# A change to a kernel

A Trainium2 kernel in raw Bass. Each change is traced through the code before it is run; then its result is given, and at the end why.

## The inputs

From the reference program:

~~~python
kernel_name = 'mk_flamingo_gated_d2_seqx_r8_46c3a9'
~~~

The reference program's inputs, by name, type and shape:

~~~text
x: float32 [16, 128, 256]
ctx_2048: float32 [16, 128, 256]
mask_Bx1x2048_fk1: float32 [16, 1, 256]
g_xattn: float32 [2]
g_ffn: float32 [2]
L0_xattn_Wq: float32 [128, 128]
L0_xattn_bq: float32 [128]
L0_xattn_Wk: float32 [128, 128]
L0_xattn_bk: float32 [128]
L0_xattn_Wv: float32 [128, 128]
L0_xattn_bv: float32 [128]
L0_ffn_gate_w: float32 [1024, 256]
L0_ffn_gate_b: float32 [1024]
L0_ffn_val_w: float32 [1024, 256]
L0_ffn_val_b: float32 [1024]
L0_ffn_out_w: float32 [256, 1024]
L0_ffn_out_b: float32 [256]
L1_xattn_q_w: float32 [256, 2048]
L1_xattn_q_b: float32 [2048]
L1_xattn_k_w: float32 [256, 2048]
L1_xattn_k_b: float32 [2048]
L1_xattn_v_w: float32 [256, 2048]
L1_xattn_v_b: float32 [2048]
L1_xattn_ki_w: float32 [256, 2048]
L1_xattn_ki_b: float32 [2048]
L1_xattn_vi_w: float32 [256, 2048]
L1_xattn_vi_b: float32 [2048]
L1_xattn_o_w: float32 [2048, 256]
L1_xattn_o_b: float32 [256]
L1_xattn_nq_s: float32 [2048]
L1_xattn_nkt_s: float32 [2048]
L1_xattn_nki_s: float32 [2048]
L1_ffn_positions: int32 [2, 128]
L1_ffn_ln1_w: float32 [256]
L1_ffn_ln2_w: float32 [256]
L1_ffn_q_w: float32 [3072, 256]
L1_ffn_kv_w: float32 [4160, 256]
L1_ffn_o_w: float32 [256, 2048]
L1_ffn_gate_w: float32 [16, 256]
L1_ffn_w1: float32 [16, 352, 256]
L1_ffn_w2: float32 [16, 256, 176]
L1_ffn_sh_gu_w: float32 [704, 256]
L1_ffn_sh_down_w: float32 [256, 352]
~~~

## The kernel

This version passes the check below. Parts that the changes do not touch are left out, as marked.

~~~python
import numpy as np
from contextlib import ExitStack
import concourse.bass as bass
from concourse import mybir
from concourse.bass import ds
F32 = mybir.dt.float32
F32R = mybir.dt.float32r
BF16 = mybir.dt.bfloat16
ALU = mybir.AluOpType
ACT = mybir.ActivationFunctionType
AX = mybir.AxisListType
P = 128
BATCHES, TOKENS, DIM = 16, 128, 256
KT = DIM // P
# ... lines 15 to 21 left out
class Scope:
# ... lines 23 to 29 left out
    def sb(self, name, shape, dt=F32):
        return self.stack.enter_context(self.nc.sbuf_tensor(f"{self.tag}_{name}", shape, dt))
    def ps(self, name, shape, dt=F32):
        return self.stack.enter_context(self.nc.psum_tensor(f"{self.tag}_{name}", shape, dt))
    def sem(self, name):
        self.sems.append(self.nc.alloc_semaphore(f"{self.tag}_{name}"))
        return self.sems[-1]
def after(eng, sem, value):
    if not (isinstance(value, int) and value <= 0):
        eng.wait_ge(sem, value)
# ... lines 40 to 51 left out
    x = stack.enter_context(nc.sbuf_tensor("x_sb", [P, BATCHES, DIM], F32))
    ident = stack.enter_context(nc.sbuf_tensor("ident", [P, P], F32))
# ... lines 54 to 64 left out
HEADS, HD = 16, 128
GW = DIM + 2
# ... lines 67 to 90 left out
    x_sb, ident = res["x"], res["ident"]
    with ExitStack() as stack:
        s = Scope(nc, stack, "a")
        ctx_sb = work.weights[1][:, :, 0:DIM]
# ... lines 95 to 106 left out
        tg = s.sb("tg", [P, 1])
# ... lines 108 to 114 left out
        xn = s.sb("xn", [P, 2, DIM])
# ... lines 116 to 129 left out
        early = prob[0:4, :, :, :].rearrange("p a t n -> p (a t n)")
# ... lines 131 to 134 left out
        add = s.sb("add", [P, DIM])
# ... lines 136 to 140 left out
        ld_w, ld_b, ld_e, ld_g = s.sem("ld_w"), s.sem("ld_b"), s.sem("ld_e"), s.sem("ld_g")
# ... lines 142 to 147 left out
        nbias_ready, xn_ready = s.sem("nbias_ready"), s.sem("xn_ready")
# ... lines 149 to 631 left out
def bit_linear_ffn(nc, res, gate_w, val_w, out_w, bias, bias_part, out_b, gate, blank_rows, work):
    x_sb, ident = res["x"], res["ident"]
    HID = 4 * DIM
    HT = HID // P
    HALF = HID // 2
    FIRST = 4
    POOLED = 4
    with ExitStack() as stack:
# ... lines 640 to 652 left out
        tg = s.sb("tg", [P, 1])
# ... lines 654 to 666 left out
        xn = s.sb("xn", [P, BATCHES, DIM])
# ... lines 668 to 695 left out
        ld_b, ld_s = s.sem("ld_b"), s.sem("ld_s")
        consts_ready, tanh_ready, obt_ready, warm_done = (s.sem(n) for n in ("consts", "tanh", "obt_r", "warm_d"))
        rows_blank, xr_own = s.sem("rows_blank"), s.sem("xr_own")
        ln_own, var_ready, rstd_ready, xn_ready = (s.sem(n) for n in ("ln_own", "var_r", "rstd_r", "xn_r"))
# ... lines 700 to 709 left out
        o_psum, x_biased, x_done = (s.sem(n) for n in ("o_psum", "x_biased", "x_done"))
# ... lines 711 to 718 left out
        with nc.Block() as block:
# ... lines 720 to 738 left out
            def _(pool):
# ... lines 740 to 751 left out
                def biased(n):
                    pool.wait_ge(xn_ready, n + 1)
                    pool.tensor_tensor(x_sb[:, n, :], x_sb[:, n, :], obt[:, :], ALU.add).then_inc(x_biased, 1)
# ... lines 755 to 769 left out
            def _(act):
# ... lines 771 to 812 left out
                def rounded_h(n, c):
                    cols = slice(HALF * c, HALF * c + HALF)
# ... lines 815 to 968 left out
            def _(dve):
# ... lines 970 to 1047 left out
                def hidden(n, c):
                    cols = slice(HALF * c, HALF * c + HALF)
# ... lines 1050 to 1065 left out
                def quantise_h(n, c):
                    cols = slice(HALF * c, HALF * c + HALF)
# ... lines 1068 to 1100 left out
                dve.wait_ge(tanh_ready, 1)
                dve.tensor_tensor(gwt[:, :], gw[:, 2:3], tg[:, :], ALU.mult).then_inc(gwt_ready, 1)
# ... lines 1103 to 1120 left out
INNER = HEADS * HD
GB = 4
GROUPS = BATCHES // GB
QUADS = HEADS // 4
GT = GB * TOKENS
# ... lines 1126 to 1132 stand in the diff
        SPAN = 4 * TOKENS
        raw, rkb = work.turned_context(), work.key_rows()
# ... lines 1135 to 1141 left out
        ssq = s.sb("ssq", [P, 2, BATCHES])
        ms = s.sb("ms", [P, 2, BATCHES])
# ... lines 1144 to 1150 stand in the diff
        ld_c, ld_b = loads
        consts, own = s.sem("consts"), s.sem("own")
        var_ready, rstd_ready, nbias_ready, xn_ready = (s.sem(n) for n in ("var_ready", "rstd_ready", "nbias_ready",
                                                                           "xn_ready"))
        turned_psum, hi_ready, lo_ready = s.sem("turned_psum"), s.sem("hi_ready"), s.sem("lo_ready")
        c_hi, c_lo = s.sem("c_hi"), s.sem("c_lo")
# ... lines 1157 to 1163 stand in the diff
                return b if b < 8 else 4 + b
            return 8 + b if b < 4 else 16 + b
        with nc.Block() as block:
            @block.sync
            def _(sp):
                fetch(sp)
            @block.gpsimd
            def _(pool):
                pool.memset(half[:, :], -0.5).then_inc(consts, 1)
                pool.memset(onesq[:, :], 1.0).then_inc(consts, 1)
                pool.memset(xn[:, :, DIM:DIM + 1], 2.0).then_inc(consts, 1)
                pool.memset(ctx_sb[:, :, DIM:DIM + 1], 2.0).then_inc(consts, 1)
# ... lines 1176 to 1179 left out
                def low_context(q):
                    pool.wait_ge(c_hi, q + 1)
                    cols = slice(SPAN * q, SPAN * q + SPAN)
# ... lines 1183 to 1193 stand in the diff
                inverse_deviation(0, 0, FIRST)
                low_context(0)
                low_context(1)
# ... lines 1197 to 1211 stand in the diff
                    cols = slice(SPAN * q, SPAN * q + SPAN)
                    act.activation(image_T[:, q, 0, :, :], raw[:, :, cols], ACT.Copy).then_inc(c_hi, 1)
                def normal_x(n):
                    act.wait_ge(nbias_ready, 1 if n < FIRST else 2)
                    act.activation(xn[:, n, 0:DIM], x_sb[:, n, :], ACT.Identity, scale=rstd[:, n:n + 1],
                                   bias=nbias[:, n:n + 1]).then_inc(xn_ready, 1)
                def high_x(m):
# ... lines 1219 to 1224 stand in the diff
                for n in range(FIRST):
                    normal_x(n)
# ... lines 1227 to 1230 left out
                for m in range(2, 8):
                    if m < 7:
                        normal_x(2 * m + 2)
                        normal_x(2 * m + 3)
                    high_x(m)
# ... lines 1236 to 1242 stand in the diff
            def _(pe):
                def turn(m):
                    pe.wait_ge(xn_ready, 2 * m + 2)
                    after(pe, lo_ready, m - 1)
                    for b in range(2):
                        for k in range(KT):
                            mm = pe.transpose(turned[m % 2][:, k, b, :], xn[:, 2 * m + b, P * k:P * k + P], ident[:, :])
                    mm.then_inc(turned_psum, 1)
                def gram_rows(w, b):
                    n = nth(w, b)
                    t = (image_T, own_T)[w]
                    if w == KEYS:
# ... lines 1255 to 1258 left out
                    y, g_, cols = y_ps[n % 4], b // 4, slice(P * (b % 4), P * (b % 4) + P)
                    for k in range(KT):
                        pe.matmul(y[:, :], t[:, g_, 0, k, cols], work.high(w, k), start=(k == 0), stop=False)
# ... lines 1262 to 1264 left out
                def spread(b):
                    pe.wait_ge(diag_ready, b + 1)
                    after(pe, rkb_ready, b - 1)
                    pe.matmul(b_ps[b % 2][:, :], onesq[:, :], diag[:, b % 4, :], start=True, stop=True).then_inc(b_psum, 1)
# ... lines 1269 to 1292 left out
            def _(dve):
# ... lines 1294 to 1307 left out
                def low_x(m):
                    dve.wait_ge(hi_ready, m + 1)
                    dve.tensor_tensor(pair_of(own_T, m, 1), turned[m % 2][:, :, :, :].rearrange("p k b t -> p k (b t)"),
                                      pair_of(own_T, m, 0).bitcast(F32), ALU.subtract).then_inc(lo_ready, 1)
                def squares(w, b):
                    n = nth(w, b)
                    t = (ctx_sb, xn)[w]
# ... lines 1315 to 1320 left out
                def mean_squares(i, w, a, b, read):
                    dve.wait_ge(y_read, read)
                    dve.tensor_scalar(ms[:, w, a:b], ssq[:, w, a:b], work.bb[:, w:w + 1], 1.0 / INNER, ALU.add, ALU.mult)\
# ... lines 1324 to 1333 stand in the diff
                mean_bias(0, 0, FIRST)
                spreads(10, BATCHES)
# ... lines 1336 to 1339 left out
                for b in range(4):
                    squares(KEYS, b)
                mean_bias(1, FIRST, BATCHES)
                for b in range(4, 8):
                    squares(KEYS, b)
# ... lines 1345 to 1347 left out
                dve.wait_ge(tanh_ready, 1)
                dve.tensor_scalar(ob[:, :], ob[:, :], tg[:, 0:1], None, ALU.mult).then_inc(ob_ready, 1)
                low_x(3)
                for b in range(8, 12):
                    squares(KEYS, b)
                low_x(4)
                low_x(5)
                for b in range(12, 16):
                    squares(KEYS, b)
                mean_squares(0, KEYS, 0, BATCHES, nth(KEYS, 15) + 1)
                low_x(6)
                low_x(7)
# ... lines 1360 to 1376 stand in the diff
QHD = 192
HALF_HID = EXPERT_HID // 2
# ... lines 1379 to 1382 left out
class EarlyExpertData:
    def __init__(self, nc, gate_w, gu_w, down_w, ln2_w):
        self.gate_w, self.gu_w, self.down_w, self.ln2_w = gate_w, gu_w, down_w, ln2_w
        floor = (nc.sbuf_base + 31) // 32 * 32
        work = 2 * HEADS * GW + 8 * GW + 2
# ... lines 1388 to 1390 left out
        def low(name, shape, dt, words):
            return at(name, shape, dt, floor + 4 * words)
        x_at = -(-work // 8) * 8
        self.big = low("big", [P, EXPERTS * 2 * W_COLS], F32R, 0)
# ... lines 1395 to 1399 left out
        self.raw_gu = low("raw_gu", [P, gu], F32, 0)
        self.ln2 = low("ln2", [P, DIM], F32, BATCHES * TOKENS + GB * DIM)
        self.d_h = low("d_h", [SH_ROWS, d], F32R, 6 * 2 * W_COLS)
        self.raw_d = low("raw_d", [SH_ROWS, d], F32, 6 * 2 * W_COLS + d)
# ... lines 1404 to 1413 left out
class QuadWeights:
    def __init__(self, nc, stack, tag, w, key_norm):
        s = Scope(nc, stack, tag)
        self.w, self.key_norm = w, key_norm
# ... lines 1418 to 1424 stand in the diff
            sp.dma_start(self.qk[:, k, :, :], self.w[layer][k][:, :, c]).then_inc(self.ld_qk, 16)
            if layer == 0:
                sp.dma_start(self.knorm[:, k, :], self.key_norm[k][:, c].broadcast_to([P, 4 * HD]))\
                  .then_inc(self.ld_qk, 16)
    def qk_loaded(self, layer, i):
        return 64 * (i + 1) if layer == 0 else 32 * (i + 1) + 64 * QUADS
    def load_v(self, sp, layer, i):
        c = ds(i * 4 * HD, 4 * HD)
        sp.dma_start(self.vo[:, :].rearrange("p (k c) -> p k c", k=KT), self.w[layer][2][:, :, c]).then_inc(self.ld_v, 16)
# ... lines 1434 to 1440 stand in the diff
        s = Scope(nc, stack, "ca")
# ... lines 1442 to 1449 stand in the diff
        v = s.sb("values", [P, 2, GB, QC])
        spare = work.weights[1][:, :, :].rearrange("p h c -> p (h c)")
# ... lines 1452 to 1454 left out
        oT_l = s.sb("oT_l", [P, 2, GB, TOKENS], F32R)
        mx = s.sb("mx", [P, 2, GB])
# ... lines 1457 to 1467 stand in the diff
        causal = beside[:, GB * DIM + DIM:GB * DIM + DIM + GT].rearrange("p (b t) -> p b t", b=GB)
        evens = s.sb("evens", [P, 2, BATCHES])
# ... lines 1470 to 1477 left out
        row_scale = (rqs, evens[:, 0, :])
        neg_scale = (nrqs, evens[:, 1, :])
        key_rows = work.key_rows()
        qk_ps = [s.ps(f"qk{k}", [P, GT]) for k in range(2)]
        v_ps = s.ps("v", [P, QC])
        turned = v_ps[:, :].rearrange("p (k b t) -> p k b t", k=KT, b=2)
        s_ps = s.ps("s", [P, GB, TOKENS])
# ... lines 1485 to 1495 stand in the diff
        exp_ready, rsum_ready, prob_ready = (s.sem(n) for n in ("exp_ready", "rsum_ready", "prob_ready"))
# ... lines 1497 to 1501 left out
        scalar_own, nbias_ready, ln_ready, xn_ready = (s.sem(n) for n in ("scalar_own", "nbias_ready", "ln_ready",
                                                                          "xn_ready"))
# ... lines 1504 to 1548 left out
        def split_qk_turn(layer, i, k):
            if k == 0 and not (layer == 0 and isinstance(i, int) and i == 0):
# ... lines 1551 to 1554 left out
        def split_o_turn(k):
            return k - 1 if 1 <= k <= 4 else None
# ... lines 1557 to 1564 stand in the diff
                    if part == "qk":
                        sp.wait_ge(wqk_lo, q * 4)
                        first.load_qk(sp, layer, i)
                    elif part == "v":
                        sp.wait_ge(wo_lo, q * 4)
                        first.load_v(sp, layer, i)
                    else:
                        sp.wait_ge(wv_lo, q + 1)
                        sp.dma_start(raw_vo[:, :].rearrange("p (h c) -> p h c", h=4), first.w[layer][3][:, ds(i * 4, 4), :])\
                          .then_inc(ld_o, 16)
                def save(g_):
                    sp.wait_ge(x_added, ADDED + g_)
                    b = slice(GB * g_, GB * g_ + GB)
                    sp.dma_start(before[b].rearrange("b p n -> p b n"), x_sb[:, b, :]).then_inc(saved, 16)
                load(0, 0, "o")
                with sp.Fori(1, QUADS) as i:
                    for part in ("qk", "v", "o"):
                        load(0, i, part)
                load(1, 0, "qk")
# ... lines 1584 to 1593 left out
                sp.dma_start(early.ln2[:, :], early.ln2_w.broadcast_to([P, DIM])).then_inc(ld_n, 16)
                with sp.Fori(1, QUADS) as i:
                    for part in ("qk", "v", "o"):
# ... lines 1597 to 1604 stand in the diff
                        act.wait_ge(kw_scaled, i * 4 + h + 1)
                    else:
                        act.wait_ge(ld_qk, first.qk_loaded(layer, i))
                    after(act, qk_psum, 2 * (q * 16 - 4 + h + 1))
                    c = slice(HD * h, HD * h + HD)
                    act.activation(wqkv_h[:, 0:2, :, c], raw_qk[:, :, :, c], ACT.Copy).then_inc(wqk_hi, 1)
                def split_v(layer, i):
                    q = i + QUADS * layer
                    act.wait_ge(ld_v, 16 * (q + 1))
                    after(act, v_psum, q * 16)
                    act.activation(wqkv_h[:, 2, :, :], raw_vo[:, :].rearrange("p (k c) -> p k c", k=KT), ACT.Copy)\
                        .then_inc(wv_hi, 1)
                def split_o(layer, i, h):
                    q = i + QUADS * layer
                    if layer == 0:
                        act.wait_ge(ow_scaled, i * 4 + h + 1)
                    else:
                        act.wait_ge(ld_o, 16 * (q + 1))
                    after(act, acc_psum, q * 16 - 4 + h + 1)
                    act.activation(wo_h[:, h, :], raw_vo[:, DIM * h:DIM * h + DIM], ACT.Copy).then_inc(wo_hi, 1)
                def copy_k(t, layer, k):
# ... lines 1626 to 1628 left out
                    if layer == 0:
                        ins = act.activation(o, i_, ACT.Identity, bias=bqk[:, 1, k % 4:k % 4 + 1])
                    else:
                        ins = act.activation(o, i_, ACT.Copy)
                    ins.then_inc(k_ready, 1)
                def exponentials(t, layer, k):
                    g_, p = k // 4, k % 2
                    act.wait_ge(nb_ready, t + 1)
                    for b in range(GB):
                        r = GB * g_ + b
                        ins = act.activation(prob[:, p, b, :], prob[:, p, b, :], ACT.Exp, bias=nb[:, p, b:b + 1],
                                             scale=row_scale[layer][:, r:r + 1], accum_out=sums[:, p, b:b + 1])
                    ins.then_inc(exp_ready, 1)
                def copy_pT(t, k):
                    act.wait_ge(pT_psum, t + 1)
                    after(act, oT_psum, t - 1)
                    act.activation(pT[:, k % 2, :, :], pT_ps[:, :, :], ACT.Copy).then_inc(pT_ready, 1)
                def round_oT(t, layer, k):
                    act.wait_ge(oT_psum, t + 1)
                    after(act, acc_psum, t - 1)
                    if layer == 0:
                        ins = act.activation(oT_h[:, k % 2, :, :], oT_ps[:, :, :], ACT.Identity,
                                             bias=bv[:, k % 4:k % 4 + 1])
                    else:
                        ins = act.activation(oT_h[:, k % 2, :, :], oT_ps[:, :, :], ACT.Copy)
# ... lines 1654 to 1665 left out
                def high_shared(n):
                    if n == 0:
                        act.wait_ge(wqk_lo, 4 * WHOLE)
                        act.wait_ge(wo_lo, 4 * WHOLE)
                        act.wait_ge(ld_s, 48)
                        act.activation(early.gw[:, :, 0, :], early.raw_g[:, :, :], ACT.Copy).then_inc(gw_hi, 1)
                    act.activation(early.half_gu(early.gu_h, n), early.half_gu(early.raw_gu, n), ACT.Copy).then_inc(gu_hi, 1)
                def high_down():
                    act.activation(early.d_h[:, :], early.raw_d[:, :], ACT.Copy).then_inc(d_hi, 1)
                def body(layer, i):
                    for k in range(16):
# ... lines 1677 to 1683 left out
                        if k == 14 and following(layer, i):
                            split_v(*following(layer, i))
# ... lines 1686 to 1694 left out
                        if split_qk_turn(layer, i, k):
                            split_qk(*split_qk_turn(layer, i, k))
                        if now in CENTRE:
                            centre(CENTRE[now])
                        if end in HALVE:
# ... lines 1700 to 1708 stand in the diff
                copy_pT(n - 1, 15)
                round_oT(n - 2, 1, 14)
                round_oT(n - 1, 1, 15)
            @block.gpsimd
            def _(pool):
                pool.memset(half[:, :], -0.5).then_inc(blank, 1)
                pool.memset(evens[:, 0, :], scale).then_inc(blank, 1)
                pool.memset(evens[:, 1, :], -scale).then_inc(blank, 1)
                pool.memset(causal, 0.0).then_inc(blank, 1)
                pool.wait_ge(blank, 4)
                pool.affine_select(out=causal, in_=causal, compare_op=ALU.is_ge, fill=-1.0e9 / scale, base=0,
                                   pattern=[[0, GB], [-1, TOKENS]], channel_multiplier=1).then_inc(blank, 1)
                def split_v(layer, i):
# ... lines 1722 to 1727 stand in the diff
                    after(pool, nbias_ready, g_)
                    pool.tensor_tensor(rstd[:, :], var[:, :], half[:, :], ALU.pow).then_inc(rstd_ready, 1)
# ... lines 1730 to 1736 left out
                    after(pool, xn_ready, GB * g_)
                    pool.tensor_tensor(rms[:, :], shrunk[:, :], half[:, :], ALU.pow).then_inc(rms_ready, 1)
                def root(g_):
                    pool.wait_ge(var_ready, GROUPS + g_ + 1)
                    pool.wait_ge(xn_ready, BATCHES + GB * g_)
                    pool.tensor_tensor(rstd[:, :], var[:, :], half[:, :], ALU.pow).then_inc(rstd_ready, 1)
                def low_shared(n):
                    pool.wait_ge(gu_hi, n + 1)
                    if n == 0:
                        pool.wait_ge(gw_hi, 1)
                        pool.tensor_tensor(early.gw[:, :, 1, :], early.raw_g[:, :, :], early.gw[:, :, 0, :].bitcast(F32),
                                           ALU.subtract).then_inc(early_lo, 1)
                    pool.tensor_tensor(early.half_gu(early.gu_l, n), early.half_gu(early.raw_gu, n),
                                       early.half_gu(early.gu_h, n).bitcast(F32), ALU.subtract).then_inc(early_lo, 1)
                def low_down():
                    pool.wait_ge(d_hi, 1)
                    pool.tensor_tensor(early.d_l[:, :], early.raw_d[:, :], early.d_h[:, :].bitcast(F32), ALU.subtract)\
                        .then_inc(early_lo, 1)
                def body(layer, i):
                    for k in range(16):
# ... lines 1757 to 1763 left out
                        if k == 14 and following(layer, i):
                            split_v(*following(layer, i))
                        pool.wait_ge(rsum_ready, t + 1)
# ... lines 1767 to 1777 stand in the diff
            @block.tensor
            def _(pe):
# ... lines 1780 to 1783 left out
                def project_qk(t, layer, g_, h, k):
                    t_ = sources[layer][k]
                    after(pe, (q_ready, k_ready)[k], t)
                    if layer == 1 and h == 0 and isinstance(t, int) and t < UNITS * (QUADS + 1):
                        pe.wait_ge(x_lo, 2 * g_ + 2)
                    c = slice(HD * h, HD * h + HD)
                    for kt in range(KT):
                        mm = product(qk_ps[k][:, :], wqkv_h[:, k, kt, c], wqkv_l[:, k, kt, c],
# ... lines 1792 to 1802 left out
                def turn(m, normal, projected):
                    pe.wait_ge(xn_ready, 2 * m + 2)
# ... lines 1805 to 1904 left out
            def _(dve):
                def copy_bias(i, h):
                    n = i * 4 + h
                    after(dve, q_ready, i * 16 - 4 + h + 1)
                    after(dve, k_ready, i * 16 - 4 + h + 1)
                    dve.tensor_scalar(bqk[:, 0, h:h + 1], allb[:, 0, ds(n, 1)], 1.0, None, ALU.mult)
                    dve.tensor_scalar(bqk[:, 1, h:h + 1], allb[:, 1, ds(n, 1)], allb[:, 3, ds(n, 1)],
                                      allb[:, 4, ds(n, 1)], ALU.mult, ALU.mult).then_inc(bias_copied, 1)
                def scale_k(i, h):
                    if h == 0:
                        dve.wait_ge(ld_qk, first.qk_loaded(0, i))
                    c = slice(HD * h, HD * h + HD)
                    for n in range(2):
                        for kt in range(KT):
                            ins = dve.tensor_tensor(raw_qk[:, 1, kt, c], raw_qk[:, 1, kt, c], knorm[:, n, c], ALU.mult)
                            if n == 0:
                                ins.then_inc(half_scaled, 1)
                        if n == 0:
                            dve.wait_ge(half_scaled, i * 8 + 2 * h + 2)
                    ins.then_inc(kw_scaled, 1)
                def split_qk(layer, i, h):
                    dve.wait_ge(wqk_hi, (i + QUADS * layer) * 4 + h + 1)
                    c = slice(HD * h, HD * h + HD)
                    for kt in range(KT):
                        ins = dve.tensor_tensor(wqkv_l[:, 0:2, kt, c], raw_qk[:, :, kt, c],
                                                wqkv_h[:, 0:2, kt, c].bitcast(F32), ALU.subtract)
                    ins.then_inc(wqk_lo, 1)
                def prepare_qk(layer, i, h):
                    if layer == 0:
                        copy_bias(i, h)
                    split_qk(layer, i, h)
                def split_o(layer, i, h):
                    c = slice(DIM * h, DIM * h + DIM)
                    if layer == 0:
                        dve.wait_ge(ld_o, 16 * (i + 1))
                        after(dve, oT_lo, i * 16 - 4 + h + 1)
                        dve.tensor_scalar(bv[:, h:h + 1], allb[:, 2, ds(i * 4 + h, 1)], 1.0, None, ALU.mult)
                        dve.tensor_scalar(raw_vo[:, c], raw_vo[:, c], tg[:, 0:1], None, ALU.mult).then_inc(ow_scaled, 1)
                    dve.wait_ge(wo_hi, (i + QUADS * layer) * 4 + h + 1)
                    dve.tensor_tensor(wo_l[:, h, :], raw_vo[:, c], wo_h[:, h, :].bitcast(F32), ALU.subtract)\
                       .then_inc(wo_lo, 1)
                def copy_q(t, layer, k):
                    dve.wait_ge(qk_psum, 2 * t + 1)
                    after(dve, s_psum, t - 1)
                    if layer == 0:
                        ins = dve.tensor_scalar(qk[:, k % 2, 0, :], qk_ps[0][:, :], bqk[:, 0, k % 4:k % 4 + 1], None,
                                                ALU.add)
                    else:
                        ins = dve.tensor_copy(qk[:, k % 2, 0, :], qk_ps[0][:, :])
                    ins.then_inc(q_ready, 1)
# ... lines 1955 to 1973 left out
                def rest_oT(t, layer, k):
                    dve.wait_ge(oT_hi, t + 1)
                    o, i_, hi = oT_l[:, k % 2, :, :], oT_ps[:, :, :], oT_h[:, k % 2, :, :].bitcast(F32)
                    if layer == 0:
                        ins = dve.scalar_tensor_tensor(o, i_, bv[:, k % 4:k % 4 + 1], hi, ALU.add, ALU.subtract)
                    else:
                        ins = dve.tensor_tensor(o, i_, hi, ALU.subtract)
# ... lines 1981 to 1986 stand in the diff
                def measure(g_):
                    dve.wait_ge(x_added, ADDED + g_)
# ... lines 1989 to 2001 left out
                def normalise(g_):
                    dve.wait_ge(ld_n, 16)
                    dve.wait_ge(rms_ready, g_ + 1)
                    after(dve, turned_psum, 2 * g_)
                    for b in range(GB):
                        n = GB * g_ + b
                        dve.wait_ge(ln_ready, n + 1)
                        dve.scalar_tensor_tensor(xn[:, b, :], x_sb[:, n, :], rms[:, b:b + 1], wb, ALU.mult, ALU.mult)\
                           .then_inc(xn_ready, 1)
# ... lines 2011 to 2023 left out
                def shrink(g_):
                    dve.wait_ge(ld_n, 32)
# ... lines 2026 to 2030 left out
                def rest_x(m):
                    dve.wait_ge(x_hi, m + 1)
                    dve.tensor_tensor(pair_of(own_T, m % 8, 1), turned.rearrange("p k b t -> p k (b t)"),
                                      pair_of(own_T, m % 8, 0).bitcast(F32), ALU.subtract).then_inc(x_lo, 1)
                def body(layer, i):
                    last = following(layer, i) is None
                    q = i + QUADS * layer
                    for k in range(16):
# ... lines 2039 to 2061 left out
                        if 8 <= k < 12 and following(layer, i) and following(layer, i)[0] == 0:
                            scale_k(following(layer, i)[1], k - 8)
                        if split_qk_turn(layer, i, k):
                            prepare_qk(*split_qk_turn(layer, i, k))
# ... lines 2066 to 2070 left out
                            normalise(NORMALISE[now])
                        if end in GAUGE:
# ... lines 2073 to 2083 stand in the diff
                quads(dve, body)
                n = 16 * WHOLE
# ... lines 2086 to 2090 left out
                dve.wait_ge(xn_ready, BATCHES + 3 * GB)
                dve.wait_ge(x_lo, PAIRS + len(FLIP))
def token_attentions(nc, res, work, ctx_in, w, cols, key_norm, out_b, gate, ln1, before, early):
    x_sb, ident = res["x"], res["ident"]
    with ExitStack() as stack:
        s = Scope(nc, stack, "c")
        own_T = early.x
        s.sb("own_T", [P, GROUPS, 2, KT, GT], F32R)
        image_T = s.sb("image_T", [P, GROUPS, 2, KT, GT], F32R)
        rqs = s.sb("rqs", [P, BATCHES])
        nrqs = s.sb("nrqs", [P, BATCHES])
        first = QuadWeights(nc, stack, "cw", w, key_norm)
        with ExitStack() as inner:
# ... lines 2104 to 2110 stand in the diff
                sp.dma_start(ctx_sb[:, :, 0:DIM], ctx_in.rearrange("b p n -> p b n")).then_inc(ld_c, 16)
# ... lines 2112 to 2119 stand in the diff
X_AHEAD, X_BUFS = 26, 40
X_SEMS = 8
RAW_BUFS = 3
IN_FLIGHT = 3
TABLE = 80
# ... lines 2125 to 2138 left out
        self.tg = s.sb("tg", [P, 1])
# ... lines 2140 to 2158 left out
        sem = self.ld_e[n % RAW_BUFS] if n < LATE else self.ld_late[n - LATE]
# ... lines 2160 to 2196 left out
def sort_and_share(nc, stack, x_sb, ident, first, early, consts, gate, slots, filled):
    PAD = EXPERTS + 4
    DEEP = 8
# ... lines 2200 to 2264 left out
    xn_ready, turned_psum, x_hi, x_lo = s.sem("xn_ready"), s.sem("turned_psum"), s.sem("x_hi"), s.sem("x_lo")
    l_psum = s.sem("l_psum")
    consts_set, own, shifted, exp_ready = s.sem("consts_set"), s.sem("own"), s.sem("shifted"), s.sem("exp_ready")
    tanh_ready, tri_ready, chosen_ready = s.sem("tanh_ready"), s.sem("tri_ready"), s.sem("chosen_ready")
# ... lines 2269 to 2334 left out
        (g_, j), p = divmod(t, SH_TILES), t % 2
# ... lines 2336 to 2434 left out
    def scalar(act):
# ... lines 2436 to 2449 left out
        def locate_lanes(b):
            n = ACT_LANES.index(b)
            after(act, found_psum, b - DEEP + 1)
            for k in range(TOPK):
                ins = act.activation(in_lane[:, b % DEEP, k, :], marks[:, TABLE:TABLE + P], ACT.Abs,
# ... lines 2455 to 2491 left out
    def vector(dve):
# ... lines 2493 to 2575 left out
        def choose(n):
            a, z = BATCHES_OF[n]
            dve.wait_ge(exp_ready, n + 1)
            for b in range(a, z):
                ins = dve.max(top[:, b, :], e[:, b, 0:EXPERTS])
# ... lines 2581 to 2583 left out
            for b in range(a, z):
                ins = dve.match_replace(rep[:, b, :], top[:, b, :], e[:, b, :], -2.0)
# ... lines 2586 to 2618 left out
        for b in range(BATCHES):
            ins = dve.max(first4[:, b, :], place[:, b, :])
# ... lines 2621 to 2627 left out
        def locate(b):
            after(dve, found_psum, b - DEEP + 1)
            if b not in ACT_LANES:
                for k in range(TOPK):
                    ins = dve.tensor_scalar(in_lane[:, b % DEEP, k, :], marks[:, TABLE:TABLE + P], lane_of[:, b, k:k + 1],
                                            None, ALU.is_equal)
                ins.then_inc(lane_ready, 1)
            for k in range(TOPK):
                c = P + b + BATCHES * k
                ins = dve.tensor_scalar(named[:, b % DEEP, k, :], marks[:, 0:TABLE], tile_of[:, b, k:k + 1], cons[:, c:c + 1],
# ... lines 2638 to 2696 left out
def routed_experts(nc, stack, x_sb, ident, first, big, sort, before, slots, results, out):
# ... lines 2698 to 2761 left out
        for g_ in range(GROUPS):
# ... lines 2763 to 2801 left out
    def scalar(act):
        def gate(t):
# ... lines 2804 to 2955 left out
def expert_layer(nc, res, early, expert_w, expert_d, consts, slots, results, filled, gate, before, out):
    x_sb, ident = res["x"], res["ident"]
# ... lines 2958 to 2960 left out
        first = ExpertWeights(nc, middle, expert_w, expert_d)
# ... lines 2962 to 2998 left out
def gated_layers(nc, io, out):
    with ExitStack() as stack:
# ... lines 3001 to 3005 left out
        before = nc.dram_tensor("x_before", (BATCHES, TOKENS, DIM), F32, kind="Internal").ap()
        early = EarlyExpertData(nc, io["d_gate_w"], io["d_gu_w"], io["d_down_w"], io["d_ln2"])
        with ExitStack() as held:
            work = KeyWork(nc, held, io["c_wkT"], io["c_wqT"], io["ctxT"])
# ... lines 3010 to 3098 left out
def kernel(**inputs):
# ... lines 3100 to 3103 left out
    io = {n: nc.dram_tensor(f"in_{n}", a.shape, mybir.dt.from_np(a.dtype), kind="ExternalInput").ap()
# ... lines 3105 to 3109 left out
~~~

## The check

Each version is built for the chip and then run in the instruction-level simulator with its race detector on. The run must end, and the outputs must be finite and agree with the reference within bounds. A version can fail by a data race, a semaphore race, a deadlock, NaN or inf, wrong values, a read of memory that it has not written, or a refusal by the build. The simulator fills memory that was never written with NaN and refuses most reads of bytes that still belong to an earlier tile. The race detector takes semaphore waits and drains, with what follows from them, as order. Queue order serves between TensorE's matmuls and transposes, except in the row-tile case below; on another engine it does not order a compute instruction's write after an earlier compute instruction's read, whatever the distance. It also counts as data races, when nothing orders them, two engines on one PSUM bank and 32-partition quadrant, reads included; two matmuls from different row tiles of one tiling mode into one bank and quadrant; and two Pool instructions in which different Q7 cores both read or both write the same 16 partitions, the cores being counted from each operand's start partition. A wait on an engine's compute instruction covers its earlier compute instructions. Most reads of SBUF or PSUM bytes last written under another tensor's name are refused, padding included.

## Change 1, to the kernel above

~~~diff
--- before.py
+++ after.py
@@ -1126,7 +1126,7 @@
 UNITS = GROUPS * 4
 def pair_of(rows, m, n):
     return rows[:, m // 2, n, :, 2 * P * (m % 2):2 * P * (m % 2) + 2 * P]
-def prepare_text_free(nc, work, x_sb, ident, xn, ctx_sb, own_T, image_T, rqs, nrqs, ob, g, loads, fetch):
+def prepare_text_free(nc, work, x_sb, ident, xn, ctx_sb, own_T, image_T, rqs, nrqs, ob, g, loads, fetch, first):
     with ExitStack() as stack:
         s = Scope(nc, stack, "r")
         FIRST = 4
@@ -1144,7 +1144,7 @@
         rr = s.sb("rr", [P, 2, BATCHES])
         junk = s.sb("junk", [P, 2, GW])
         diag = s.sb("diag", [P, 4, P])
-        tg = s.sb("tg", [P, 1])
+        tg = first.tg
         turned = [s.ps(f"turned{k}", [P, KT, 2, P]) for k in range(2)]
         y_ps = [s.ps(f"y{k}", [P, GW]) for k in range(4)]
         b_ps = [s.ps(f"b{k}", [P, P]) for k in range(2)]
@@ -1157,7 +1157,7 @@
         y_psum, y_read, ms_own, ms_ready, rr_ready = (s.sem(n) for n in ("y_psum", "y_read", "ms_own", "ms_ready",
                                                                          "rr_ready"))
         diag_ready, b_psum, rkb_ready = s.sem("diag_ready"), s.sem("b_psum"), s.sem("rkb_ready")
-        tanh_ready, ob_ready, x_biased, rq_ready = (s.sem(n) for n in ("tanh_ready", "ob_ready", "x_biased", "rq_ready"))
+        tanh_ready, ob_ready, rq_ready = (s.sem(n) for n in ("tanh_ready", "ob_ready", "rq_ready"))
         KEYS, QUERIES = 0, 1
         def nth(w, b):
             if w == KEYS:
@@ -1183,11 +1183,24 @@
                     pool.tensor_tensor(image_T[:, q, 1, :, :], raw[:, :, cols], image_T[:, q, 0, :, :].bitcast(F32),
                                        ALU.subtract)\
                         .then_inc(c_lo, 1)
-                def biased(n):
-                    if n == 0:
-                        pool.wait_ge(ob_ready, 1)
-                    pool.wait_ge(xn_ready, n + 1)
-                    pool.tensor_tensor(x_sb[:, n, :], x_sb[:, n, :], ob[:, :], ALU.add).then_inc(x_biased, 1)
+                def scale_keys():
+                    pool.wait_ge(first.ld_qk, first.qk_loaded(0, 0))
+                    k = first.qk[:, 1, :, :]
+                    for n in range(2):
+                        norm = first.knorm[:, n, :].unsqueeze(1).broadcast_to([P, KT, 4 * HD])
+                        ins = pool.tensor_tensor(k, k, norm, ALU.mult)
+                        if n == 0:
+                            ins.then_inc(first.half_scaled, 8)
+                            pool.wait_ge(first.half_scaled, 8)
+                    ins.then_inc(first.kw_scaled, 4)
+                def low_qk(k):
+                    pool.wait_ge(first.wqk_hi, 2 * k + 2)
+                    pool.tensor_tensor(first.low[:, k, :, :], first.qk[:, k, :, :], first.high[:, k, :, :].bitcast(F32),
+                                       ALU.subtract).then_inc(first.wqk_lo, 2)
+                def low_v():
+                    pool.wait_ge(first.wv_hi, 1)
+                    pool.tensor_tensor(first.low[:, 2, :, :], first.vo[:, :].rearrange("p (k c) -> p k c", k=KT),
+                                       first.high[:, 2, :, :].bitcast(F32), ALU.subtract).then_inc(first.wv_lo, 1)
                 def inverse_root(i, w, a, b):
                     pool.wait_ge(ms_ready, i + 1)
                     pool.tensor_tensor(rr[:, w, a:b], ms[:, w, a:b], half[:, a:b], ALU.pow).then_inc(rr_ready, 1)
@@ -1197,15 +1210,15 @@
                 inverse_deviation(1, FIRST, BATCHES)
                 low_context(2)
                 low_context(3)
-                for n in range(4):
-                    biased(n)
+                scale_keys()
                 inverse_root(0, KEYS, 0, BATCHES)
-                for n in range(4, 8):
-                    biased(n)
+                low_v()
                 inverse_root(1, QUERIES, 0, 8)
-                for n in range(8, BATCHES):
-                    biased(n)
+                low_qk(0)
+                low_qk(1)
                 inverse_root(2, QUERIES, 8, BATCHES)
+                pool.wait_ge(first.wqk_lo, 4)
+                pool.wait_ge(first.wv_lo, 1)
             @block.scalar
             def _(act):
                 def high_context(q):
@@ -1219,6 +1232,19 @@
                     act.wait_ge(turned_psum, m + 1)
                     act.activation(pair_of(own_T, m, 0), turned[m % 2][:, :, :, :].rearrange("p k b t -> p k (b t)"), ACT.Copy)\
                         .then_inc(hi_ready, 1)
+                def high_v():
+                    act.wait_ge(first.ld_v, 16)
+                    act.activation(first.high[:, 2, :, :], first.vo[:, :].rearrange("p (k c) -> p k c", k=KT), ACT.Copy)\
+                        .then_inc(first.wv_hi, 1)
+                def high_qk(k):
+                    act.wait_ge(first.ld_qk, first.qk_loaded(0, 0))
+                    if k == 1:
+                        act.wait_ge(first.kw_scaled, 4)
+                    act.activation(first.high[:, k, :, :], first.qk[:, k, :, :], ACT.Copy).then_inc(first.wqk_hi, 2)
+                def diagonal(b):
+                    after(act, b_psum, b - 3)
+                    act.activation(diag[:, b % 4, :], ident[:, :], ACT.Copy, scale=rr[:, KEYS, b:b + 1])\
+                        .then_inc(diag_ready, 1)
                 act.wait_ge(work.ld_ct, 16)
                 for q in range(4):
                     high_context(q)
@@ -1236,7 +1262,15 @@
                     if m == 2:
                         act.wait_ge(ld_b, 32)
                         act.activation(tg[:, :], g[:, :], ACT.Tanh).then_inc(tanh_ready, 1)
+                high_v()
+                high_qk(0)
+                high_qk(1)
+                act.wait_ge(rr_ready, 1)
+                diagonal(0)
+                diagonal(1)
                 for b in range(BATCHES):
+                    if b + 2 < BATCHES:
+                        diagonal(b + 2)
                     act.wait_ge(b_psum, b + 1)
                     act.activation(rkb[:, b, :], b_ps[b % 2][:, :], ACT.Copy).then_inc(rkb_ready, 1)
             @block.tensor
@@ -1324,10 +1358,6 @@
                         .then_inc(ms_own, 1)
                     dve.wait_ge(ms_own, i + 1)
                     dve.tensor_scalar(ms[:, w, a:b], ms[:, w, a:b], 0.0, 1e-6, ALU.max, ALU.add).then_inc(ms_ready, 1)
-                def diagonal(b):
-                    after(dve, b_psum, b - 3)
-                    dve.tensor_scalar(diag[:, b % 4, :], ident[:, :], rr[:, KEYS, b:b + 1], None, ALU.mult)\
-                       .then_inc(diag_ready, 1)
                 spreads(0, FIRST)
                 means(0, FIRST)
                 spreads(FIRST, 10)
@@ -1360,17 +1390,14 @@
                 for b in range(4, 8):
                     squares(QUERIES, b)
                 mean_squares(1, QUERIES, 0, 8, nth(QUERIES, 7) + 1)
-                dve.wait_ge(rr_ready, 1)
                 for i in range(8):
-                    diagonal(2 * i)
-                    diagonal(2 * i + 1)
                     squares(QUERIES, 8 + i)
                 mean_squares(2, QUERIES, 8, BATCHES, nth(QUERIES, 15) + 1)
                 dve.wait_ge(rr_ready, 3)
                 dve.tensor_scalar(rqs[:, :], rr[:, QUERIES, :], float(HD) ** -0.5, None, ALU.mult).then_inc(rq_ready, 1)
                 dve.tensor_scalar(nrqs[:, :], rr[:, QUERIES, :], -float(HD) ** -0.5, None, ALU.mult).then_inc(rq_ready, 1)
                 dve.wait_ge(rq_ready, 2)
-                dve.wait_ge(x_biased, BATCHES)
+                dve.wait_ge(ob_ready, 1)
 LAYERS = 2
 WHOLE = LAYERS * QUADS
 EXPERTS, EXPERT_HID, SHARED_HID, TOPK = 16, 176, 352, 4
@@ -1418,7 +1445,14 @@
         self.qk = s.sb("raw_qk", [P, 2, KT, 4 * HD])
         self.vo = s.sb("raw_vo", [P, KT * 4 * HD])
         self.knorm = s.sb("knorm", [P, 2, 4 * HD])
-        self.ld_qk, self.ld_v = s.sem("ld_qk"), s.sem("ld_v")
+        self.high = s.sb("wqkv_h", [P, 3, KT, 4 * HD], F32R)
+        self.low = s.sb("wqkv_l", [P, 3, KT, 4 * HD], F32R)
+        self.ob = s.sb("ob", [P, DIM])
+        self.tg = s.sb("tg", [P, 1])
+        self.cols = s.sb("cols", [P, 5, HEADS])
+        self.ld_qk, self.ld_v, self.ld_cols = s.sem("ld_qk"), s.sem("ld_v"), s.sem("ld_cols")
+        self.half_scaled, self.kw_scaled = s.sem("half_scaled"), s.sem("kw_scaled")
+        self.wqk_hi, self.wqk_lo, self.wv_hi, self.wv_lo = (s.sem(n) for n in ("wqk_hi", "wqk_lo", "wv_hi", "wv_lo"))
     def load_qk(self, sp, layer, i):
         c = ds(i * 4 * HD, 4 * HD)
         for k in range(2):
@@ -1434,7 +1468,7 @@
     def fetch(self, sp):
         self.load_qk(sp, 0, 0)
         self.load_v(sp, 0, 0)
-def attend_tokens(nc, x_sb, ident, image_T, own_T, first, cols, gate, work, rqs, nrqs, ln1, before, early):
+def attend_tokens(nc, x_sb, ident, image_T, own_T, first, work, rqs, nrqs, ln1, before, early):
     QC = 4 * HD
     scale = float(QHD) ** -0.5
     with ExitStack() as stack:
@@ -1442,8 +1476,7 @@
         sources = ((own_T, image_T), (own_T, own_T))
         rows = early.rows
         raw_qk, raw_vo, knorm, ld_qk, ld_v = first.qk, first.vo, first.knorm, first.ld_qk, first.ld_v
-        wqkv_h = s.sb("wqkv_h", [P, 3, KT, QC], F32R)
-        wqkv_l = s.sb("wqkv_l", [P, 3, KT, QC], F32R)
+        wqkv_h, wqkv_l, allb, tg = first.high, first.low, first.cols, first.tg
         wo_h = s.sb("wo_h", [P, 4, DIM], F32R)
         wo_l = s.sb("wo_l", [P, 4, DIM], F32R)
         qk = s.sb("qk", [P, 2, 2, GT])
@@ -1457,11 +1490,8 @@
         nb = s.sb("nb", [P, 2, GB])
         sums = s.sb("sums", [P, 2, GB])
         rsum = s.sb("rsum", [P, 2, GB])
-        allb = s.sb("allb", [P, 5, HEADS])
         bqk = s.sb("bqk", [P, 2, 4])
         bv = s.sb("bv", [P, 4])
-        g = s.sb("g", [P, 1])
-        tg = s.sb("tg", [P, 1])
         beside = work.weights[0][:, :, :].rearrange("p h c -> p (h c)")[:, BATCHES * TOKENS:]
         xn = beside[:, 0:GB * DIM].rearrange("p (b c) -> p b c", b=GB)
         wb = beside[:, GB * DIM:GB * DIM + DIM]
@@ -1485,11 +1515,11 @@
         pT_ps = s.ps("pT", [P, GB, TOKENS])
         oT_ps = s.ps("oT", [P, GB, TOKENS])
         acc = s.ps("acc", [P, GB, DIM])
-        ld_o, ld_b, ld_n = s.sem("ld_o"), s.sem("ld_b"), s.sem("ld_n")
-        bias_copied, half_scaled, tanh_ready = s.sem("bias_copied"), s.sem("half_scaled"), s.sem("tanh_ready")
-        kw_scaled, ow_scaled = s.sem("kw_scaled"), s.sem("ow_scaled")
-        wqk_hi, wqk_lo, wv_hi, wv_lo, wo_hi, wo_lo = (
-            s.sem(n) for n in ("wqk_hi", "wqk_lo", "wv_hi", "wv_lo", "wo_hi", "wo_lo"))
+        ld_o, ld_n = s.sem("ld_o"), s.sem("ld_n")
+        bias_copied, ow_scaled, x_biased = s.sem("bias_copied"), s.sem("ow_scaled"), s.sem("x_biased")
+        half_scaled, kw_scaled = first.half_scaled, first.kw_scaled
+        wqk_hi, wqk_lo, wv_hi, wv_lo = first.wqk_hi, first.wqk_lo, first.wv_hi, first.wv_lo
+        wo_hi, wo_lo = s.sem("wo_hi"), s.sem("wo_lo")
         qk_psum, q_ready, k_ready = (s.sem(n) for n in ("qk_psum", "q_ready", "k_ready"))
         v_psum, v_ready = s.sem("v_psum"), s.sem("v_ready")
         s_psum, s_read, mx_ready, nb_ready = (s.sem(n) for n in ("s_psum", "s_read", "mx_ready", "nb_ready"))
@@ -1557,8 +1587,6 @@
         with nc.Block() as block:
             @block.sync
             def _(sp):
-                sp.dma_start(allb[:, :, :], cols).then_inc(ld_b, 16)
-                sp.dma_start(g[:, :], gate.broadcast_to([P, 1])).then_inc(ld_b, 16)
                 sp.dma_start(wb, ln1.broadcast_to([P, DIM])).then_inc(ld_n, 16)
                 def load(layer, i, part):
                     q = i + QUADS * layer
@@ -1597,8 +1625,6 @@
                         load(1, i, part)
             @block.scalar
             def _(act):
-                act.wait_ge(ld_b, 32)
-                act.activation(tg[:, :], g[:, :], ACT.Tanh).then_inc(tanh_ready, 1)
                 def split_qk(layer, i, h):
                     q = i + QUADS * layer
                     if layer == 0:
@@ -1700,9 +1726,6 @@
                             high_shared(HALVE[end])
                         if end == DOWN:
                             high_down()
-                split_v(0, 0)
-                for h in range(4):
-                    split_qk(0, 0, h)
                 copy_k(0, 0, 0)
                 quads(act, body)
                 n = 16 * WHOLE
@@ -1722,6 +1745,9 @@
                     pool.wait_ge(wv_hi, i + QUADS * layer + 1)
                     pool.tensor_tensor(wqkv_l[:, 2, :, :], raw_vo[:, :].rearrange("p (k c) -> p k c", k=KT),
                                        wqkv_h[:, 2, :, :].bitcast(F32), ALU.subtract).then_inc(wv_lo, 1)
+                def biased(g_):
+                    for n in range(GB * g_, GB * g_ + GB):
+                        pool.tensor_tensor(x_sb[:, n, :], x_sb[:, n, :], first.ob[:, :], ALU.add).then_inc(x_biased, 1)
                 def scalars(g_):
                     pool.wait_ge(var_ready, g_ + 1)
                     after(pool, ln_ready, GB * g_)
@@ -1767,11 +1793,12 @@
                         pool.tensor_tensor(prob[:, k % 2, :, :], prob[:, k % 2, :, :],
                                            rsum[:, k % 2, :].unsqueeze(2).broadcast_to([P, GB, TOKENS]), ALU.mult)\
                             .then_inc(prob_ready, 1)
+                        if layer == 0 and isinstance(i, int) and i == 0 and k < GROUPS:
+                            biased(k)
                         if end in HALVE:
                             low_shared(HALVE[end])
                         if end == DOWN:
                             low_down()
-                split_v(0, 0)
                 quads(pool, body)
                 root(2)
                 pool.wait_ge(early_lo, 4)
@@ -1981,6 +2008,8 @@
                     ins.then_inc(oT_lo, 1)
                 def add_group(q, k):
                     g_ = ((k - 3) // 4) % 4
+                    if isinstance(q, int) and q == 0:
+                        dve.wait_ge(x_biased, BATCHES if g_ == GROUPS - 2 else GB * (g_ + 1))
                     dve.wait_ge(acc_psum, q * 16 + (k - 3) + 1)
                     b = slice(GB * g_, GB * g_ + GB)
                     dve.tensor_tensor(x_sb[:, b, :], x_sb[:, b, :], acc[:, :, :], ALU.add).then_inc(x_added, 1)
@@ -2073,11 +2102,9 @@
                             gauge(GAUGE[end])
                         if end in SHRINK:
                             shrink(SHRINK[end])
-                dve.wait_ge(ld_b, 32)
-                dve.wait_ge(tanh_ready, 1)
+                dve.wait_ge(first.ld_cols, 16)
                 for h in range(4):
-                    scale_k(0, h)
-                    prepare_qk(0, 0, h)
+                    copy_bias(0, h)
                 copy_q(0, 0, 0)
                 for b in range(2):
                     copy_v(v_count(0, 0, b), 0, b)
@@ -2104,7 +2131,7 @@
             i = Scope(nc, inner, "ci")
             xn = i.sb("xn", [P, BATCHES, DIM + 1])
             ctx_sb = i.sb("ctx", [P, BATCHES, DIM + 1])
-            ob = i.sb("ob", [P, DIM])
+            ob = first.ob
             g = i.sb("g", [P, 1])
             loads = ld_c, ld_b = i.sem("ld_c"), i.sem("ld_b")
             def fetch(sp):
@@ -2112,8 +2139,9 @@
                 sp.dma_start(ob[:, :], out_b.broadcast_to([P, DIM])).then_inc(ld_b, 16)
                 sp.dma_start(g[:, :], gate.broadcast_to([P, 1])).then_inc(ld_b, 16)
                 first.fetch(sp)
-            prepare_text_free(nc, work, x_sb, ident, xn, ctx_sb, own_T, image_T, rqs, nrqs, ob, g, loads, fetch)
-        attend_tokens(nc, x_sb, ident, image_T, own_T, first, cols, gate, work, rqs, nrqs, ln1, before, early)
+                sp.dma_start(first.cols[:, :, :], cols).then_inc(first.ld_cols, 16)
+            prepare_text_free(nc, work, x_sb, ident, xn, ctx_sb, own_T, image_T, rqs, nrqs, ob, g, loads, fetch, first)
+        attend_tokens(nc, x_sb, ident, image_T, own_T, first, work, rqs, nrqs, ln1, before, early)
 PAIRS_ALL = BATCHES * TOKENS * TOPK
 SLOT_TILES = PAIRS_ALL // P + EXPERTS - 1
 X_OWN, X_LOOSE = BATCHES, 16
~~~

### Trace

1. Hunks in order.
- `prepare_text_free` takes `first`; `tg` becomes `first.tg`; `x_biased` leaves this function.
- Pool: `biased` goes out. `scale_keys`, `low_qk`, `low_v` come in, with closing waits `wqk_lo` 4 and `wv_lo` 1.
- ACT: gains `high_v`, `high_qk`, `diagonal` (slots `diag[:, b % 4]`, `rr[:, KEYS, b]`).
- DVE: loses `diagonal` and the wait `rr_ready` 1; its last wait is now `ob_ready` 1.
- `QuadWeights`: gains `high`, `low`, `ob`, `tg`, `cols` and nine semaphores beyond its two loads' pair.
- `attend_tokens`: aliases those, drops the loads of `allb` and `g`, the tanh, and the first splits on ACT, Pool and DVE. Pool gets `biased(g_)` at k = 0..3 of quad 0; `add_group` gets an `x_biased` wait. DVE's prologue becomes `ld_cols` 16 plus four `copy_bias`.
- `token_attentions`: `ob = first.ob`; `cols` is fetched on `first.ld_cols`.

2. Space. `high` and `low` are 3·2·512·4 = 12288 B each; `ob` 1024, `cols` 320, `tg` 4. In the second phase `high`, `low`, `allb` and `tg` existed already, so it grows by about 1 KiB. In the first phase `high`, `low` and `cols` are new while `ob` and `tg` merely move. Visible parts there: x 16384, ident 512, work 10322 words = 41288, own_T and image_T 65536, QuadWeights 16384 + 24576 + 1348, xn and ctx 32896, small tensors about 5.5 KiB. That is near 204,500 B against about 208 KiB. Residents in omitted lines prevent a full total; the printed part fits. PSUM stays at 2 + 4 + 2 = 8 banks.

3. First loads. `load_qk(0, 0)` does 2·(16 + 16) = 64, and `qk_loaded(0, 0)` = 64, so Pool and ACT wait for the full total. `ld_v` 16 is the full increment of its one DMA.

4. `scale_keys`. `k` is [P, 2, 512], and the norm is broadcast to the same shape. The n = 0 multiply adds 8 to `half_scaled`, Pool waits 8, then n = 1 adds 4 to `kw_scaled`. Do later counts agree? For i = 1, h = 0, `scale_k` waits 8 + 0 + 2 = 10, its own two increments on top of 8. `kw_scaled` for quad 1 starts at 5. Both agree.

5. Splits. `high_qk(0)` brings `wqk_hi` to 2 and `high_qk(1)` to 4 after `kw_scaled` 4. `low_qk(0)` waits 2 and `low_qk(1)` waits 4; `wqk_lo` ends at 4. `low_v` waits `wv_hi` 1. Readers and writers of `qk`, `vo` and `high` are ordered. Pool's own write of qk[:, 1] reaches `low_qk(1)` through kw_scaled → ACT → wqk_hi. The compute increments of 2, 4 and 8 are unusual: the Trainium skill's quick reference names 1 for compute semaphores. No printed builder rule turns that into a refusal, so it remains a small risk.

6. Does the first block deadlock? ACT reaches `high_v` after high_x(7), which needs PE turns and DVE `low_x`, not late Pool work. Pool passes `scale_keys` on DMA alone and then does `inverse_root(0)` on `ms_ready` 1, from DVE before low_x(6). ACT's wait `rr_ready` 1 is thus met. `inverse_root(1)` needs the first eight query squares. No printed wait makes ACT need Pool work after that.

7. `diagonal`. b = 0 and 1 need no wait. At loop b = 0, diagonal(2) goes first (threshold -1), then `b_psum` 1. Middle: diagonal(6) waits `b_psum` 3, which covers spread(2), the last reader of slot 2. Last: diagonal(15) waits 12, covering spread(11) in slot 3. PE's spread(b) wants diag b + 1, already issued. The ring closes. ACT's wait on `rr_ready` 1 replaces the DVE wait for `rr`; DVE's remaining query reads follow `rr_ready` 3.

8. Bias into x. Pool's biased(0..3) give `x_biased` 4, 8, 12, 16. For g_ = 0, 1 and 2 DVE waits 4, 8 and 16. Is group 3 uncovered when its add falls in a register-indexed quad? `BATCHES if g_ == GROUPS - 2` already waits for all 16 at group 2, which closes that. `first.ob` was scaled before `ob_ready` 1, awaited in the first block.

9. `tg` and `cols`. `tg` is written by ACT's tanh and DVE waits `tanh_ready` 1 in the first block. `cols` is awaited by DVE with `ld_cols` 16, the whole increment.

10. Removed blocks and their waits. The old prologue ran `prepare_qk(0, 0, h)`: `copy_bias`, then `split_qk`, whose last subtract did `then_inc(wqk_lo, 1)`. Weights' low halves came from DVE behind the bias writes, so the first projection through those halves gave PE → `qk_psum` an order after `bqk`. Now `wqk_lo` is already 4 on entry, from Pool.

11. What orders `bqk` now? DVE issues `dve.tensor_scalar(bqk[:, 0, h:h + 1], ...)` for four heads and then `copy_q(0, 0, 0)`. Its waits are `dve.wait_ge(qk_psum, 1)` and `after(dve, s_psum, -1)`, which emits nothing. It reads `bqk[:, 0, 0:1]` as a pointer scalar. `qk_psum` 1 comes from PE's matmuls on `own_T` and `first.high`/`first.low`, all from the earlier block. The printed start of `project_qk` waits only for `after(q_ready, 0)`, which is empty.

12. Could queue order serve? The Trainium skill's VectorE page says the DRAIN does not make a same-engine read-after-write safe and that a semaphore is needed. Three more `copy_bias` pairs lie between, but outside TensorE the check takes only waits and drains, with what follows from them, as order. So distance does not close it.

13. Could `bias_copied` close it? `copy_bias` increments it, but no printed line waits on it: neither the new prologue nor `copy_q` does. The rest of PE's body and three lines of `copy_k` are left out, so a wait there is not visible.

14. ACT has the same exposure: `copy_k(0, 0, 0)` is now its first work and reads `bqk[:, 1, 0:1]`, written by DVE after the `ld_cols` DMA. Its visible operands offer no order with DVE, since PE's projection no longer depends on DVE. Here even the values could be stale if PE is quick.

15. Weighing. Counts, rings, the x_biased thresholds and the visible space hold. The certain change is the lost order from `copy_bias` to the first `copy_q` and `copy_k`, formerly carried by `wqk_lo`. On the printed lines these accesses to `bqk` are unordered, and they come at the very start of the second block. The forecast is a data race on `bqk`; the main doubt is an unseen PE wait on `bias_copied`.

Verdict before the run: it fails with a data race (chance of passing: 42 in 100).

### Result

The version failed with a data race.

~~~text
RaceCondition: Single-core race (core 0)
READ(ca_bqk) without proper synchronization with prior op WRITE(ca_bqk) which is DVE instruction #754, but this READ is only synchronized with DVE instructions through #753.
Prior Instruction I-16419 : DVE TensorScalarPtr wait:S[cw_ld_cols]>=16 out=[dt.float32@ca_bqk_set:[[8, 128], [1, 1]]] in=[dt.float32@cw_cols_set:[[80, 128], [1, 1]], 1] op0=AluOpType.mult reverse0=False op1=AluOpType.bypass reverse1=False apply_transpose=False is_tensor_scalar_addr=False is_scalar_tensor_tensor=False is_tensor_tensor_scan=False negate_second_output=False 
Current Instruction I-16428 : DVE TensorScalarPtr wait:S[ca_qk_psum]>=1 out=[dt.float32@ca_qk_set:[[2048, 128], [1, 512]]] in=[dt.float32@ca_qk0_set:[[512, 128], [1, 512]], dt.float32@ca_bqk_set:[[8, 128], [1, 1]]] op0=AluOpType.add reverse0=False op1=AluOpType.bypass reverse1=False apply_transpose=False is_tensor_scalar_addr=False is_scalar_tensor_tensor=False is_tensor_tensor_scan=False negate_second_output=False  update:S[ca_q_ready]++1
~~~

## Trying a fix

Steps 11 and 14 found it: DVE #754 writes `bqk[:, 0, 0:1]` after `ld_cols` 16, and `copy_q`, behind `qk_psum` 1, is synchronized only through #753. Both DVE and ACT need `bias_copied` 4 before their first reads; `copy_bias` already increments it.

~~~diff
--- before.py
+++ after.py
@@ -1727,4 +1727,5 @@
                         if end == DOWN:
                             high_down()
+                act.wait_ge(bias_copied, 4)
                 copy_k(0, 0, 0)
                 quads(act, body)
@@ -2106,4 +2107,5 @@
                 for h in range(4):
                     copy_bias(0, h)
+                dve.wait_ge(bias_copied, 4)
                 copy_q(0, 0, 0)
                 for b in range(2):
~~~

Four `copy_bias` calls raise `bias_copied` to exactly 4, and each increment covers the earlier `bqk` write of its call. Both consumers then follow all eight writes. DVE reaches the increments after the `cols` DMA alone, so neither wait can deadlock. Later quads keep their order through `split_qk` and `wqk_lo`. The remaining risk is a second race, hidden so far, around the moved splits or the `x_biased` adds in omitted lines. Chance of passing: 84 in 100.

The patched version passed the check.

The run confirms that the two waits order the `bqk` accesses for the whole check; the ACT wait was not tested alone, and the patched version was not run on a chip. It cures the fault. The try's "Both DVE and ACT need `bias_copied` 4 before their first reads" asks too much: the first `copy_q` and the first `copy_k` read head 0 alone, which the first increment covers. The count of 4 also covers the bias columns that later units of quad 0 read. One PE wait at the first `project_qk` would serve the DVE reader through `qk_psum`; whether it would serve `copy_k` depends on that function's left-out lines (not run). The forecast's "Later quads keep their order through `split_qk` and `wqk_lo`" rests on left-out PE lines.

## Why change 1 failed

The deciding rule is the checker's: outside TensorE, only waits and drains, with what follows from them, give order. In the passing kernel the printed prologue gave that order for head 0. `copy_bias(0, 0)` stood before `scale_k(0, 1)`, in which DVE waited for `half_scaled` 4, a count that includes its own increments made after those writes. The same `scale_k(0, 1)` raised `kw_scaled` to 2, and ACT waited for that in `split_qk(0, 0, 1)` before `copy_k(0, 0, 0)`. The change moved the scaling and the splits to the earlier block, and both waits left with them. `wqk_lo` also stood behind the bias writes, but PE's wait on it is left out.

For the DVE pair, the Trainium skill's VectorE page says one intervening DVE op removed the measured staleness, and seven writes lie between, so stale data there is unlikely (not run). The ACT read of `bqk[:, 1, 0:1]` is cross-engine, with no printed order; that is a real hazard on a chip, though DVE's early start makes it narrow (not run).

The trace in hindsight. The forecast was right, by the right cause. Steps 10 and 11 decided it.
Step 1 is false: "nine semaphores beyond its two loads' pair". There are seven: `ld_cols`, `half_scaled`, `kw_scaled`, `wqk_hi`, `wqk_lo`, `wv_hi`, `wv_lo`.
Step 12, "that a semaphore is needed", is incomplete: the same page says one intervening DVE op also removes the staleness.
Steps 10 and 15 name only `wqk_lo` as the old carrier and miss the waits on `half_scaled` and `kw_scaled`, which ordered the head 0 bias writes before the first `copy_q` and `copy_k` on printed lines.
The result settles step 13 for the DVE read: no unseen wait orders it. Step 14's ACT exposure is not in the message; the patched version adds a wait for it. The patched version keeps the increments of 2, 4 and 8, which settles step 5's build doubt. Steps 10 and 14 leaned on PE and `copy_k` lines left out.

To carry over. When work that raised a semaphore moves to another engine or an earlier block, list every write that stood in front of the old increment, and check that each later reader, on the same engine or another, still has a wait or an explicit drain, or what follows from them, covering that write.
